# Residual rows loaded straight into a three-deep x2 row ring, with a new order of the second projection's units and a new overlay of the weight area

A Trainium2 kernel in raw Bass for eight cores, reviewed for correctness before it was run.

## The reference

~~~python
import numpy as np
import jax
import jax.numpy as jnp
def _softmax(x, axis=-1):
    return jax.nn.softmax(x, axis=axis)
def _gelu(x):
    return jax.nn.gelu(x, approximate=True)
def _silu(x):
    return jax.nn.silu(x)
def _sigmoid(x):
    return jax.nn.sigmoid(x)
def _layernorm(x, axis=-1, eps=1e-5):
    m = jnp.mean(x, axis=axis, keepdims=True)
    v = jnp.var(x, axis=axis, keepdims=True)
    return (x - m) / jnp.sqrt(v + eps)
def _scatter_add(tgt, idx, src, axis=0):
    return tgt.at[idx].add(src)
def _segment_sum(src, seg, n):
    return jax.ops.segment_sum(src, seg, n)
kernel_name = 'mk_seq_preln_d1_jaxref_2048_1550b5'
def setup_inputs(seed: int = 0):
    np.random.seed(seed)
    _w = jnp.asarray
    def _L0_attn_setup():
        import math
        import jax, jax.numpy as jnp
        import numpy as np
        B, S, D, H, DH = (2, 2048, 2048, 16, 128)
        def _alibi_slopes(n):
            def pow2(m):
                start = 2 ** (-2 ** (-(math.log2(m) - 3)))
                return [start * start ** i for i in range(m)]
            if math.log2(n).is_integer():
                return pow2(n)
            c = 2 ** math.floor(math.log2(n))
            return pow2(c) + _alibi_slopes(2 * c)[0::2][:n - c]
        def _alibi_mask(n_heads, q_len, kv_len):
            slopes = jnp.asarray(np.array(_alibi_slopes(n_heads), dtype=np.float32))
            bias = slopes[:, None, None] * jnp.arange(kv_len, dtype=jnp.float32)[None, None, :]
            i = jnp.arange(q_len)[:, None]
            j = jnp.arange(kv_len)[None, :]
            causal = jnp.where(j > i, -jnp.inf, 0.0).astype(jnp.float32)
            return causal[None, :, :] + bias
        key = jax.random.key(seed)
        k1, k2, k3, k4, k5 = jax.random.split(key, 5)
        scale = 1.0 / math.sqrt(D)
        return {'resid_pre': jax.random.normal(k1, (B, S, D), dtype=jnp.float32), 'Wq': jax.random.normal(k2, (H * DH, D), dtype=jnp.float32) * scale, 'Wk': jax.random.normal(k3, (H * DH, D), dtype=jnp.float32) * scale, 'Wv': jax.random.normal(k4, (H * DH, D), dtype=jnp.float32) * scale, 'Wo': jax.random.normal(k5, (D, H * DH), dtype=jnp.float32) * scale}
    _L0_attn_in = _L0_attn_setup()
    def _L0_ffn_setup():
        import jax, jax.numpy as jnp
        import numpy as np
        K = 2
        SCALING = 16.0 / 16.0
        key = jax.random.key(seed)
        ks = jax.random.split(key, 7)
        B, T, D, O, E, R = (2, 4096, 2048, 2048, 8, 16)
        return {'x': jax.random.normal(ks[0], (B, T, D), dtype=jnp.float32), 'W': jax.random.normal(ks[1], (O, D), dtype=jnp.float32) * (1.0 / np.sqrt(D)), 'b': jax.random.normal(ks[2], (O,), dtype=jnp.float32) * 0.02, 'lora_A': jax.random.normal(ks[3], (E, R, D), dtype=jnp.float32) * (1.0 / np.sqrt(D)), 'lora_B': jax.random.normal(ks[4], (E, O, R), dtype=jnp.float32) * 0.02, 'gate_w': jax.random.normal(ks[5], (E, D), dtype=jnp.float32) * 0.02, 'gate_b': jax.random.normal(ks[6], (E,), dtype=jnp.float32) * 0.02}
    _L0_ffn_in = _L0_ffn_setup()
    _d = {
        "L0_attn_resid_pre": _L0_attn_in["resid_pre"],
        "L0_attn_Wq": _L0_attn_in["Wq"],
        "L0_attn_Wk": _L0_attn_in["Wk"],
        "L0_attn_Wv": _L0_attn_in["Wv"],
        "L0_attn_Wo": _L0_attn_in["Wo"],
        "L0_ffn_W": _L0_ffn_in["W"],
        "L0_ffn_b": _L0_ffn_in["b"],
        "L0_ffn_lora_A": _L0_ffn_in["lora_A"],
        "L0_ffn_lora_B": _L0_ffn_in["lora_B"],
        "L0_ffn_gate_w": _L0_ffn_in["gate_w"],
        "L0_ffn_gate_b": _L0_ffn_in["gate_b"],
    }
    _x0 = _d["L0_attn_resid_pre"]
    _d["L0_attn_resid_pre"] = jax.random.normal(jax.random.fold_in(jax.random.key(seed), 1), (16, 2048, 2048), dtype=_x0.dtype)
    del _x0
    return _d
def reference(L0_attn_resid_pre, L0_attn_Wq, L0_attn_Wk, L0_attn_Wv, L0_attn_Wo, L0_ffn_W, L0_ffn_b, L0_ffn_lora_A, L0_ffn_lora_B, L0_ffn_gate_w, L0_ffn_gate_b):
    def _L0_attn_ref(resid_pre, Wq, Wk, Wv, Wo):
        import math
        import jax, jax.numpy as jnp
        import numpy as np
        B, S, D, H, DH = (2, 2048, 2048, 16, 128)
        def _alibi_slopes(n):
            def pow2(m):
                start = 2 ** (-2 ** (-(math.log2(m) - 3)))
                return [start * start ** i for i in range(m)]
            if math.log2(n).is_integer():
                return pow2(n)
            c = 2 ** math.floor(math.log2(n))
            return pow2(c) + _alibi_slopes(2 * c)[0::2][:n - c]
        def _alibi_mask(n_heads, q_len, kv_len):
            slopes = jnp.asarray(np.array(_alibi_slopes(n_heads), dtype=np.float32))
            bias = slopes[:, None, None] * jnp.arange(kv_len, dtype=jnp.float32)[None, None, :]
            i = jnp.arange(q_len)[:, None]
            j = jnp.arange(kv_len)[None, :]
            causal = jnp.where(j > i, -jnp.inf, 0.0).astype(jnp.float32)
            return causal[None, :, :] + bias
        b, s, d = resid_pre.shape
        q = (resid_pre @ Wq.T).reshape(b, s, H, DH)
        k = (resid_pre @ Wk.T).reshape(b, s, H, DH)
        v = (resid_pre @ Wv.T).reshape(b, s, H, DH)
        scores = jnp.einsum('bqhd,bkhd->bhqk', q, k) / math.sqrt(DH)
        scores = jnp.clip(scores, -1024.0, 1024.0)
        scores = scores + _alibi_mask(H, s, s)[None]
        attn = jax.nn.softmax(scores.astype(jnp.float32), axis=-1).astype(q.dtype)
        z = jnp.einsum('bhqk,bkhd->bqhd', attn, v)
        out = jnp.einsum('bqhd,ohd->bqo', z, Wo.reshape(d, H, DH))
        return out
    def _L0_ffn_ref(x, W, b, lora_A, lora_B, gate_w, gate_b):
        import jax, jax.numpy as jnp
        import numpy as np
        K = 2
        SCALING = 16.0 / 16.0
        orig_shape = x.shape
        D = orig_shape[-1]
        O = W.shape[0]
        x_flat = x.reshape(-1, D)
        base = x_flat @ W.T + b
        logits = x_flat @ gate_w.T + gate_b
        topk_logits, topk_idx = jax.lax.top_k(logits, K)
        gates = jax.nn.softmax(topk_logits, axis=-1)
        xA = jnp.einsum('nd,erd->ner', x_flat, lora_A)
        delta_all = jnp.einsum('ner,eor->neo', xA, lora_B)
        delta_topk = jnp.take_along_axis(delta_all, topk_idx[:, :, None], axis=1)
        lora_update = jnp.sum(delta_topk * gates[:, :, None], axis=1)
        out = base + SCALING * lora_update
        return out.reshape(*orig_shape[:-1], O)
    x = L0_attn_resid_pre
    x = x + _L0_attn_ref(_layernorm(x, axis=-1), L0_attn_Wq, L0_attn_Wk, L0_attn_Wv, L0_attn_Wo)
    x = x + _L0_ffn_ref(_layernorm(x, axis=-1), L0_ffn_W, L0_ffn_b, L0_ffn_lora_A, L0_ffn_lora_B, L0_ffn_gate_w, L0_ffn_gate_b)
    return x
~~~

## The kernel before

This version passed the check below.

Parts that the change does not touch are left out, as marked.

~~~python
import math
from contextlib import ExitStack
import numpy as np
import concourse.bass as bass
import concourse.mybir as mybir
from concourse.bass_utils import run_bass_kernel_spmd
F32 = mybir.dt.float32
BF16 = mybir.dt.bfloat16
AF = mybir.ActivationFunctionType
ALU = mybir.AluOpType
AX = mybir.AxisListType
P = 128
D = 2048
NH = 16
DH = 128
NDC = 16
NT = 16
SEQL = 2048
NSEQ = 2
NCORES = 8
SLOPES = [2.0 ** (-0.5 * (h + 1)) for h in range(NH)]
DK = [min(15, int(136.0 / (128.0 * s)) + 1) for s in SLOPES]
HALF_HEADS = (0, 1)
CHUNK_HEADS = (2, 3)
PAIR_HEADS = (4, 5)
GROUP_HEADS = tuple(range(6, 16))
VS = 130
LAG = 2
ZR = 3
BSLOT = 12
BFILL = 12
NB = 64
_bias_off = {}
_c = 0
for _h in range(NH):
    _bias_off[_h] = _c
    _c += {0: (DK[_h] + 1) * 2, 1: (DK[_h] + 1) * 2, 2: DK[_h] + 1, 3: DK[_h] + 1,
           4: DK[_h] + 2, 5: DK[_h] + 2}.get(_h, 16)
CST_IOTA8 = _c; _c += 8
CST_EPS = _c; _c += 1
CST_MHALF = _c; _c += 1
CST_NCOL = _c
# ... lines 43 to 63 left out
SPANS = [head_spans(h) for h in range(NH)]
SPAN0 = [sum(len(SPANS[k]) for k in range(h)) for h in range(NH + 1)]
ALL = [(h, k) + SPANS[h][k] for h in range(NH) for k in range(len(SPANS[h]))]
NSP = len(ALL)
MASKED = []
# ... lines 69 to 72 left out
NQT = NH * NT
def step_groups(h):
    out = []
    if h < 0:
        for i in range(NT):
            out.append(("v", 0, i))
            if i >= 4 and i % 2 == 0 and i < 14:
                out.append(("q" if i % 4 == 0 else "k", 0, i // 4 - 1))
        return out + [("k", 0, 2), ("q", 0, 3), ("k", 0, 3)]
    if h == NH - 1:
# ... lines 83 to 87 left out
    if h // 2 + 1 < NH // 2:
        out += [("v", h // 2 + 1, 8 * (h % 2) + i) for i in range(4 if h == NH - 3 else 8)]
    if h + 1 < NH:
        for g in range(4 if h + 1 < NH - 2 else 3):
            out += [("q", h + 1, g), ("k", h + 1, g)]
        if h + 1 == NH - 1:
            out.pop()
    else:
        out += [("b", n // 4, n % 4) for n in range(BFILL)]
    return out
def later_groups():
    return [("b", n // 4, n % 4) for n in range(BFILL, NB)] + [("c", n, 0) for n in range(NB)]
GROUPS = {h: step_groups(h) for h in range(-1, NH)}
XB = 6
FIRST_WEIGHTS = {2: "wv", 7: "wq", 9: "wk"}
GROUP0 = {h: sum(len(GROUPS[k]) for k in range(-1, h)) for h in range(-1, NH + 1)}
PLACE = {grp: GROUP0[h] + n for h in range(-1, NH) for n, grp in enumerate(GROUPS[h])}
PLACE.update({grp: GROUP0[NH] + n for n, grp in enumerate(later_groups())})
NU = len(PLACE)
def unit_b(s, b):
    return NU * s + PLACE[("b", b // 4, b % 4)]
def unit_c(s, c):
    return NU * s + PLACE[("c", c, 0)]
def ln_first(s, i):
    return 16 * s + i
def ln_second(s, i):
    return 32 + 16 * s + i
def first_groups(i):
    n = next(k for k, grp in enumerate(GROUPS[-1]) if grp == ("v", 0, i))
    last = next((k for k, grp in enumerate(GROUPS[-1]) if grp == ("v", 0, i + 1)), len(GROUPS[-1]))
    return n, last
def slot_cuts(h):
    cost = []
    for (kind, _, _) in GROUPS[h]:
        cost += [1 if kind == "v" else 2] * NDC
    n, total, cuts, done, k = len(SPANS[h]), sum(cost), [], 0, 0
    if h < NH - 1:
        due = [total * (j + 1) / n for j in range(n)]
    else:
        own = 2 * NDC * sum(kind != "b" for (kind, _, _) in GROUPS[h])
        due = [own * (j + 1) / BSLOT for j in range(BSLOT)]
        due += [own + (total - own - 2 * NDC) * (j + 1) / (n - BSLOT) for j in range(n - BSLOT)]
        due += [total - NDC, total]
    for j in range(len(due)):
        while k < len(cost) and done < due[j]:
            done += cost[k]
            k += 1
        cuts.append(k)
    return cuts
CUTS = [slot_cuts(h) for h in range(NH)]
def slot_work(t):
    h = ALL[min(t, NSP - 1)][0]
    k = t - SPAN0[h]
    m0, m1 = 0 if k == 0 else CUTS[h][k - 1], CUTS[h][k]
    return h, m0, m1, range(m0 // NDC, m1 // NDC)
SLOT_OF = {GROUPS[_h][_n]: _t for _t in range(NSP + LAG) for (_h, _m0, _m1, _ends) in [slot_work(_t)]
           for _n in _ends}
def c_unit(c):
    k, j = c // 16, c % 16
    og = (j // 4 + 2) % 4 if k == 3 else j // 4
    return 4 * k + j % 4, og
XA_AT = {4 * _i + 15: _i for _i in range(NT)}
WT_AT = {(82 + _i % 4 if _i >= 12 else 16 * (_i // 4) + 30 + _i % 4): _i for _i in range(NT)}
NX_LOAD = {15 * _j: _j for _j in range(NT)}
NX_STAT = {15 * _j + 10 + _k: (_j, _k) for _j in range(NT) for _k in range(4)}
NX_RSTD = {15 * _j + 15: _j for _j in range(NT)}
NX_NORM = {15 * _j + 16 + _k: (_j, _k) for _j in range(NT) for _k in range(4)}
NX_TURN = {15 * _j + 21: _j for _j in range(NT)}
NX_SAVE = {15 * _j + 26: _j for _j in range(NT)}
assert max(NX_SAVE) < SPAN0[8]
Z_DONE, Z_TURN = {}, {}
for _n, (_h, _k, _c2, _q0, _q1) in enumerate(ALL):
    if _c2 % 4 == 3 and _q0 == _c2:
        if _h < NH - 1:
            Z_DONE[_n + LAG] = (_h, _c2 // 4)
        else:
            Z_TURN.update({_t: _c2 // 4 for _t in range(_n + LAG + 1, NSP)
                           if ALL[_t][3] == 4 * (_c2 // 4) + 6 and ALL[_t][4] == ALL[_t][3] + 1})
assert all(_t - SPAN0[NH - 1] < BSLOT for _t, _g in Z_TURN.items() if _g == 0) and len(Z_TURN) == 3
B_DONE = {SLOT_OF[("b", _n // 4, _n % 4)] + 1: _n for _n in range(BFILL - 1)}
_row = {_n // 4: _t for _t, _n in B_DONE.items() if _n % 4 == 3}
ROW_SCALE = {_row[_i]: _i for _i in range(2)}
ROW_NORM = {_row[_i] + 1 + _k: (_i, _k) for _i in range(2) for _k in range(4)}
ROW_TURN = {_row[_i] + 7: _i for _i in range(2)}
assert max(ROW_NORM) < NSP and max(ROW_TURN) < NSP + LAG
WO_LOAD = {SLOT_OF[("k", NH - 1, _q)]: _q for _q in range(4)}
CONVERT = (4, 13, 16, 26, 30)
def z_ring(s, h, g):
    return 4 * ((NH - 1) * s + h) + g
class Sems:
    NAMES = ("pp_mm", "pp_ev", "sc_mm", "clip", "mask", "exp", "av_mm",
             "rcp", "zn", "zx0", "zx1", "zx2", "ones", "bn", "st", "lnv", "rs", "neg", "nmr", "ap",
             "tp_mm", "tp_cp", "tz_mm", "tz_cp",
             "xq0", "xq1", "xt0", "xt1", "xs0", "xs1", "xr0", "xr1", "xr2", "xr3",
             "mt0", "mt1", "xa_mm", "gate", "gexp", "wx", "wt_mm", "wt_cp", "cst", "cstb", "lag", "fbx0", "fbx1", "fbx2", "fbx3", "fbz", "fba",
             "xl0", "xl1", "xl2", "xl3", "xl4", "xl5", "warm", "xc0", "xc1", "xc2", "xc3", "x2s0", "x2s1",
             "wob", "wfb", "wv", "wq", "wk", "bt",
             "wol0", "wol1", "wol2", "wol3", "wfl0", "wfl1", "wfl2", "wfl3",
             ) + tuple(f"{n}{i}" for n in ("cc", "os") for i in range(8))
    def __init__(self, nc, es):
        self.all = {n: es.enter_context(nc.semaphore("s_" + n)) for n in self.NAMES}
    def __getitem__(self, name):
        return self.all[name]
def overlay(nc, es, hold, nbytes, *sets):
    out = {}
    for tensors in sets:
        with ExitStack() as st:
            for name, cols, dt in tensors:
                out[name] = st.enter_context(nc.sbuf_tensor(name + "t", [P, cols], dt))
    es.enter_context(nc.sbuf_tensor(hold, [P, nbytes // 2], BF16))
    return out
def build_program():
    nc = bass.Bass("TRN2", target_bir_lowering=False)
    D_ = {}
    for name, shape in (("x", [NSEQ, NT, P, D]), ("wq", [NH, P, NDC, DH]),
# ... lines 203 to 206 left out
        D_[name] = nc.dram_tensor(name, shape, F32, kind="ExternalInput")
    D_["x2"] = nc.dram_tensor("x2d", [NSEQ, NT, P, D], F32, kind="Internal")
    D_["xr"] = nc.dram_tensor("xrd", [4, P, NDC * 512], BF16, kind="Internal")
    D_["wob"] = nc.dram_tensor("wobd", [4, P, NDC * 512], BF16, kind="Internal")
    D_["wfb"] = nc.dram_tensor("wfbd", [4, P, NDC * 512], BF16, kind="Internal")
    D_["out"] = nc.dram_tensor("out", [NSEQ, NT, P, D], F32, kind="ExternalOutput")
    es = ExitStack()
    with es:
        S = Sems(nc, es)
        B = {}
        def sbuf(name, cols, dt):
            return es.enter_context(nc.sbuf_tensor(name + "t", [P, cols], dt))
# ... lines 219 to 225 left out
             ("Zp2", 4096, BF16), ("na0", D, BF16), ("na1", D, BF16),
             ("Zp3", 4096, BF16), ("nt0", D, BF16), ("nt1", D, BF16)],
            [("fbz", D, F32), ("Zc", NDC * 256, BF16)] + [(f"dx{i}", 512, F32) for i in range(8)]))
        B.update(overlay(
            nc, es, "A_", 65536,
            [("QT1", SEQL, BF16), ("KT1", SEQL, BF16), ("va0", NT * 2 * VS, BF16),
             ("va1", NT * 2 * VS, BF16)] + [(f"sp{i}", 512, F32) for i in range(3)]
            + [("zr2", 512, BF16), ("A12", (32768 - 30976) // 2 - 512, BF16), ("wv", NDC * 256, BF16),
               ("wq", NDC * DH, BF16), ("wk", NDC * DH, BF16), ("QT0", SEQL, BF16),
               ("KT0", SEQL, BF16)] + [(f"xc{i}", 512, F32) for i in range(4)],
            [("A01", 16384, BF16), ("x2r0", D, F32), ("x2r1", D, F32),
             ("xm0", D, BF16), ("xm1", D, BF16)],
            [("wf", 4 * NDC * 512, BF16)]))
        B.update(overlay(nc, es, "R_", 4096, [(f"pr{i}", 512, BF16) for i in range(4)],
                         [("bt", D, BF16)]))
        for i in range(2):
            B[f"zr{i}"] = sbuf(f"zr{i}t", 512, BF16)
        for i in range(4):
            B[f"wl{i}"] = sbuf(f"wl{i}", 128, BF16)
        B["wxT"] = [B[f"wl{i % 12}"][:, :] if i % 12 < 4 else
                    B[f"zr{i % 12 // 4 - 1}"][:, i % 4 * 128:(i % 4 + 1) * 128] for i in range(NT)]
        B["wxa"] = [sbuf(f"wxa{i}", 128, BF16) for i in range(4)]
        B["cst"] = sbuf("cstt", CST_NCOL, F32)
        B["idb"] = sbuf("idbt", P, BF16)
        B["lag"] = sbuf("lagt", NDC * 136, BF16)
        B["gb"] = sbuf("gbt", 8, F32)
        B["gt"] = sbuf("gtt", 188, F32)
        B["zc"] = sbuf("zc", 4, F32)
        B["bs"] = [sbuf(f"bs{i}", 24, F32) for i in range(2)]
        B["mv"] = [sbuf(f"mv{i}", 6, F32) for i in range(2)]
        for n in ("pp", "ps"):
            B[n] = [es.enter_context(nc.psum_tensor(f"{n}{i}", [P, 512], F32)) for i in range(2)]
        B["pz"] = [es.enter_context(nc.psum_tensor(f"pz{i}", [P, 512], F32)) for i in range(4)]
# ... lines 259 to 269 left out
    return nc
def sync_program(e, B, D_, S):
    e.dma_start(B["cst"][:, :], D_["cst"].ap()).then_inc(S["cst"], 16)
    e.dma_start(B["gb"][:, :], D_["gb"].ap()).then_inc(S["cst"], 16)
    def z_transpose(s, h, g):
        r = z_ring(s, h, g)
        e.wait_ge(S["zn"], NQT * s + 16 * h + 4 * g + 4)
        e.dma_start(bass.AP(B["zT"], g * NDC * 512 + h * 512, [[4 * NDC * 512, P], [128, 4], [1, 128]]),
                    B[f"zr{r % ZR}"][:, :], transpose=True).then_inc(S[f"zx{r % ZR}"], 16)
    def load_residual(s, b):
        if b >= 4:
            e.wait_ge(S["pp_ev"], unit_b(s, b - 4) + 1)
        e.dma_start(B[f"xc{b % 4}"][:, :],
                    D_["x"].ap()[s][b // 4][:, b % 4 * 512:(b % 4 + 1) * 512]
                    ).then_inc(S[f"xc{b % 4}"], 16)
    def second_transpose(s, i):
        e.wait_ge(S["ap"], ln_second(s, i) + 1)
        e.wait_ge(S["pp_mm"], unit_b(s, 4 * i + 3) + 1)
        e.dma_start(transposed_out(B["zT"], i), B[f"xm{i % 2}"][:, :],
                    transpose=True).then_inc(S[f"mt{i % 2}"], 16)
    for s in range(NSEQ):
        for t in range(NSP + LAG):
            if t in Z_DONE:
                h, g = Z_DONE[t]
# ... lines 294 to 296 left out
                if s == 0 and h == 8 and g == 0:
                    for b in range(2):
                        e.wait_ge(S[f"xs{b}"], 16 * 8)
                z_transpose(s, h, g)
            if t in WO_LOAD:
                q = WO_LOAD[t]
                if s == 0 and q == 0:
                    e.wait_ge(S["wob"], 256)
                e.wait_ge(S["pp_mm"], NU * s + PLACE[("k", NH - 1, q)] + 1)
                load_quarter(e, B["wo"], D_["wob"], q, S[f"wol{q}"])
            if s == 0 and t in NX_LOAD:
                j = NX_LOAD[t]
                e.wait_ge(S["ap"], 16 if j < 2 else 16 + j - 1)
                e.dma_start(B[f"xq{j % 2}"][:, :], D_["x"].ap()[1][j]).then_inc(S[f"xq{j % 2}"], 16)
            if s == 0 and t in NX_TURN:
                j = NX_TURN[t]
                e.wait_ge(S["ap"], 16 + j + 1)
                if j >= 2:
                    e.wait_ge(S[f"xs{j % 2}"], 16 * (j // 2))
                e.dma_start(B[f"nt{j % 2}"][:, :].rearrange("p (c t) -> p c t", t=128),
                            B[f"na{j % 2}"][:, :], transpose=True).then_inc(S[f"xt{j % 2}"], 16)
            if s == 0 and t in NX_SAVE:
                j = NX_SAVE[t]
                e.wait_ge(S[f"xt{j % 2}"], 16 * (j // 2 + 1))
                e.dma_start(D_["xr"].ap()[j // 4][:, j % 4 * D:(j % 4 + 1) * D],
                            B[f"nt{j % 2}"][:, :]).then_inc(S[f"xs{j % 2}"], 16)
            if t == SPAN0[NH - 1]:
                for b in range(4):
                    load_residual(s, b)
            if t in B_DONE:
                load_residual(s, B_DONE[t] + 4)
            if t in ROW_TURN:
                second_transpose(s, ROW_TURN[t])
        for b in range(BFILL + 3, NB):
            load_residual(s, b)
            if b % 4 == 1:
                second_transpose(s, (b - 9) // 4)
        second_transpose(s, 14)
        for c in range(NB):
            i, og = c_unit(c)
            if c == 0:
                e.wait_ge(S["pp_mm"], unit_b(s, NB - 4) + 1)
            for q in {2: (0,), 6: (1,), 8: (2, 3)}.get(c, ()):
                e.wait_ge(S["pp_mm"], unit_b(s, NB - 3) + 1)
                e.dma_start(B["fbx"][:, q * 512:(q + 1) * 512],
                            D_["fb"].ap()[:, q * 512:(q + 1) * 512]).then_inc(S[f"fbx{q}"], 16)
            if c == 8:
                second_transpose(s, 15)
            if c == 32:
                e.wait_ge(S["pp_mm"], unit_c(s, 16))
                e.dma_start(B["fbz"][:, :], D_["fb"].ap()).then_inc(S["fbz"], 16)
            if c == 48:
                e.wait_ge(S["pp_mm"], unit_c(s, 32))
            if c >= 8:
                e.wait_ge(S[f"os{c % 8}"], 16 * (8 * s + c // 8))
            e.wait_ge(S[f"x2s{i % 2}"], 16 * (8 * s + i // 2 + 1))
            e.dma_start(c_chunk(B, c), D_["x2"].ap()[s][i][:, og * 512:(og + 1) * 512]
                        ).then_inc(S[f"cc{c % 8}"], 16)
    for b in range(8):
        e.wait_ge(S[f"os{b}"], 16 * 16)
def transposed_out(t, i):
    return bass.AP(t, (i // 4) * NDC * 512 + (i % 4) * 128, [[4 * NDC * 512, P], [512, NDC], [1, 128]])
def c_chunk(B, c):
    return B[f"{'cx' if c < 48 else 'dx'}{c % 8}"][:, :]
def ones_columns(B, k):
    return bass.AP(B[f"va{k}"], 128, [[NT * 2 * VS, P], [VS, 2 * NT], [1, 1]])
def load_first_weights(e, B, D_, S, names=("wv", "wq", "wk")):
    for w in names:
        e.dma_start(B[w][:, :], D_[w].ap()[0].rearrange("p c o -> p (c o)")).then_inc(S[w], 16)
def load_x(e, i, B, D_, S):
    if i >= XB:
        e.wait_ge(S["ap"], i - XB + 1)
    e.dma_start(B[f"xb{i % XB}"][:, :], D_["x"].ap()[0][i]).then_inc(S[f"xl{i % XB}"], 16)
def add_bias(e, s, c, B, S):
    i, og = c_unit(c)
    fb = B["fbx" if c < 48 else "fbz"]
    e.wait_ge(S[f"cc{c % 8}"], 16 * (8 * s + c // 8 + 1))
    if c < 16 and c % 4 == 0:
        e.wait_ge(S[f"fbx{og}"], 16 * (s + 1))
    if c == 48:
        e.wait_ge(S["fbz"], 16 * (s + 1))
    e.tensor_tensor(c_chunk(B, c), c_chunk(B, c), fb[:, og * 512:(og + 1) * 512],
                    ALU.add).then_inc(S["fba"], 1)
def load_quarter(e, out, src, q, sem):
    for k in range(4):
        e.dma_start(out[:, q * 8192 + k * 2048:q * 8192 + (k + 1) * 2048],
                    src.ap()[q][:, k * 2048:(k + 1) * 2048]).then_inc(sem, 16)
def pool_program(e, B, D_, S):
    e.memset(B["gt"][:, 176:177], 0.0).then_inc(S["warm"], 1)
    for i in range(NT):
        load_x(e, i, B, D_, S)
# ... lines 388 to 395 left out
    for s in range(NSEQ):
# ... lines 397 to 400 left out
            e.wait_ge(S["wfb"], 256)
        for k in range(8):
            e.wait_ge(S["pp_mm"], unit_b(s, 12 + 5 * k))
            e.dma_start(B["wf"][:, k * 2048:(k + 1) * 2048],
                        D_["wfb"].ap()[k // 4][:, k % 4 * 2048:(k % 4 + 1) * 2048]
                        ).then_inc(S[f"wfl{k // 4}"], 16)
        for c in range(NB):
            add_bias(e, s, c, B, S)
            if c == 3:
                for b in range(2):
                    e.wait_ge(S[f"x2s{b}"], 16 * (8 * s + 8))
                e.wait_ge(S["ap"], ln_second(s, NT - 1) + 1)
                load_quarter(e, B["wf"], D_["wfb"], 2, S["wfl2"])
            if c == 7:
                for b in range(2):
                    e.wait_ge(S[f"mt{b}"], 16 * (8 * s + 8))
                e.wait_ge(S["pp_ev"], unit_b(s, NB - 1) + 1)
                load_quarter(e, B["wf"], D_["wfb"], 3, S["wfl3"])
            if s == 0 and c in (20, 30):
                for b in range(2):
                    e.wait_ge(S[f"xs{b}"], 16 * 8)
                q = c // 10
                load_quarter(e, B["xnT"], D_["xr"], q, S[f"xr{q}"])
            if s == 0 and c == 55:
                for b in range(8):
                    e.wait_ge(S[f"os{b}"], 16 * 6)
                e.wait_ge(S["fba"], 48)
                load_quarter(e, B["xnT"], D_["xr"], 0, S["xr0"])
                load_quarter(e, B["xnT"], D_["xr"], 1, S["xr1"])
            if s == 0 and c == 59:
                e.wait_ge(S["pp_mm"], unit_c(0, 52))
                load_first_weights(e, B, D_, S)
        if s == 0:
            e.wait_ge(S["pp_mm"], unit_c(0, NB - 1) + 1)
            for k in range(2):
                e.memset(ones_columns(B, k), 1.0).then_inc(S["ones"], 1)
    e.wait_ge(S["wv"], 16 * (NH // 2) * NSEQ)
    for w in ("wq", "wk"):
        e.wait_ge(S[w], 16 * NH * NSEQ)
def attn_pool(e, s, fill, B, D_, S):
    done = NU * s
    for h in range(NH):
        if h == 0:
            e.wait_ge(S["pp_mm"], done + PLACE[("v", 0, NT - 1)] + 1)
            e.dma_start(B["wv"][:, :],
                        D_["wv"].ap()[1].rearrange("p c o -> p (c o)")).then_inc(S["wv"], 16)
            for w in ("wq", "wk"):
                e.wait_ge(S["pp_mm"], done + PLACE[(w[1], 0, 3)] + 1)
                e.dma_start(B[w][:, :],
                            D_[w].ap()[1].rearrange("p c o -> p (c o)")).then_inc(S[w], 16)
        if s == 0 and h == 1:
            e.dma_start(B["lag"][:, :], D_["lag"].ap()).then_inc(S["lag"], 16)
        for k, (c, q0, q1) in enumerate(SPANS[h]):
# ... lines 454 to 464 left out
            for n in slot_work(sp)[3]:
                kind, x, y = GROUPS[h][n]
                if kind == "v" and y == NT - 1 and x + 1 < NH // 2:
                    e.wait_ge(S["pp_mm"], done + GROUP0[h] + n + 1)
                    e.dma_start(B["wv"][:, :],
                                D_["wv"].ap()[x + 1].rearrange("p c o -> p (c o)")).then_inc(S["wv"], 16)
                if kind in ("q", "k") and y == 3 and x + 1 < NH:
                    e.wait_ge(S["pp_mm"], done + GROUP0[h] + n + 1)
                    e.dma_start(B["w" + kind][:, :],
                                D_["w" + kind].ap()[x + 1].rearrange("p c o -> p (c o)")
                                ).then_inc(S["w" + kind], 16)
def norm_scale(e, n, B, S):
# ... lines 477 to 484 left out
    e.activation(mv[:, 5:6], mv[:, 4:5], AF.Identity, scale=mv[:, 3:4]).then_inc(S["nmr"], 1)
def norm(e, n, src, dst, B, S):
    mv = B["mv"][n % 2]
    norm_scale(e, n, B, S)
# ... lines 489 to 491 left out
def first_evict(e, n, B, S):
    kind, x, y = GROUPS[-1][n]
    pp = B["pp"][n % 2]
    e.wait_ge(S["pp_mm"], n + 1)
    if kind == "v":
        out = bass.AP(B["va0"], y * 2 * VS, [[NT * 2 * VS, P], [VS, 2], [1, 128]])
        e.activation(out, pp[:, 0:256].rearrange("p (h d) -> p h d", d=128), AF.Identity).then_inc(S["pp_ev"], 1)
    elif kind == "q":
        e.activation(B["QT0"][:, y * 512:(y + 1) * 512], pp[:, :], AF.Identity,
                     scale=1.0 / math.sqrt(DH)).then_inc(S["pp_ev"], 1)
    else:
        e.activation(B["KT0"][:, y * 512:(y + 1) * 512], pp[:, :], AF.Identity).then_inc(S["pp_ev"], 1)
def norm_quarter(e, n, k, src, dst, B, S):
    mv = B["mv"][n % 2]
# ... lines 506 to 511 left out
def next_norm(e, sp, B, S):
    if sp in NX_RSTD:
        norm_scale(e, ln_first(1, NX_RSTD[sp]), B, S)
    if sp in NX_NORM:
        j, k = NX_NORM[sp]
        n = ln_first(1, j)
        if k == 0:
            if j < 2:
                e.wait_ge(S["tp_mm"], 4 * NT)
            else:
                e.wait_ge(S[f"xt{j % 2}"], 16 * (j // 2))
        norm_quarter(e, n, k, B[f"xq{j % 2}"], B[f"na{j % 2}"], B, S)
def gate_exp(e, s, g, B, S):
    m = 4 * s + g
    e.wait_ge(S["warm"], 2)
    e.wait_ge(S["gate"], GATE_N * m + GATE_EXP)
    e.activation(B["gt"][:, 176:180], B["gt"][:, 172:176], AF.Exp).then_inc(S["gexp"], 1)
def scalar_program(e, B, D_, S):
    e.wait_ge(S["warm"], 1)
    e.activation(B["gt"][:, 177:178], B["gt"][:, 176:177], AF.Exp).then_inc(S["warm"], 1)
    e.wait_ge(S["cst"], 32)
    for i in range(NT + 3):
        n, last = first_groups(i - 3) if i >= 3 else (0, 0)
        if n < last:
            first_evict(e, n, B, S)
        if i < NT:
            if i >= 4:
                e.wait_ge(S["tp_mm"], 4 * (i - 3))
            norm(e, ln_first(0, i), B[f"xb{i % XB}"], B[f"xn{i % 4}"], B, S)
        for m in range(n + 1, last):
            first_evict(e, m, B, S)
    for s in range(NSEQ):
        for sp, (h, k, c, q0, q1) in enumerate(ALL):
# ... lines 545 to 547 left out
            for col, w, bcol in span_pieces(h, c, q0, q1):
                x = e.activation(B[f"pr{sp % 4}"][:, col:col + w], B[f"sp{sp % 3}"][:, col:col + w],
                                 AF.Exp, bias=B["cst"][:, bcol:bcol + 1])
            x.then_inc(S["exp"], 1)
            if s == 0:
                next_norm(e, sp, B, S)
            if sp in ROW_SCALE:
                i = ROW_SCALE[sp]
                e.wait_ge(S["pp_ev"], unit_b(s, 4 * i + 3) + 1)
                e.dma_start(D_["x2"].ap()[s][i], B[f"x2r{i}"][:, :]).then_inc(S[f"x2s{i}"], 16)
                norm_scale(e, ln_second(s, i), B, S)
            if sp in ROW_NORM:
                i, n = ROW_NORM[sp]
                norm_quarter(e, ln_second(s, i), n, B[f"x2r{i}"], B[f"xm{i}"], B, S)
        for i in range(2, NT):
            if i in (6, 10, 14):
                gate_exp(e, s, i // 4 - 1, B, S)
            e.wait_ge(S["pp_ev"], unit_b(s, 4 * i + 3) + 1)
            e.dma_start(D_["x2"].ap()[s][i], B[f"x2r{i % 2}"][:, :]).then_inc(S[f"x2s{i % 2}"], 16)
            e.wait_ge(S[f"mt{i % 2}"], 16 * (8 * s + i // 2))
            norm(e, ln_second(s, i), B[f"x2r{i % 2}"], B[f"xm{i % 2}"], B, S)
        for c in range(NB):
            if c == 11:
                gate_exp(e, s, 3, B, S)
            i, og = c_unit(c)
            e.wait_ge(S["pp_ev"], unit_c(s, c) + 1)
            e.dma_start(D_["out"].ap()[s][i][:, og * 512:(og + 1) * 512],
                        c_chunk(B, c)).then_inc(S[f"os{c % 8}"], 16)
def chunk_stats(e, n, k, src, B, S):
    if k == 0 and n >= 2:
        e.wait_ge(S["st"], n - 1)
    x = e.bn_stats(B["bs"][n % 2][:, 6 * k:6 * k + 6], src)
# ... lines 580 to 585 left out
def evict(e, s, h, n, B, S):
    kind, x, y = GROUPS[h][n]
    if kind == "b":
        b_evict(e, s, 4 * x + y, B, S)
        return
    g = NU * s + GROUP0[h] + n
    pp = B["pp"][g % 2]
    e.wait_ge(S["pp_mm"], g + 1)
    if kind == "v":
        out = bass.AP(B[f"va{x % 2}"], y * 2 * VS, [[NT * 2 * VS, P], [VS, 2], [1, 128]])
        e.tensor_copy(out, pp[:, 0:256]).then_inc(S["pp_ev"], 1)
    elif kind == "q":
        e.tensor_scalar(B[f"QT{x % 2}"][:, y * 512:(y + 1) * 512], pp[:, :], 1.0 / math.sqrt(DH),
                        None, ALU.mult).then_inc(S["pp_ev"], 1)
    else:
        e.tensor_copy(B[f"KT{x % 2}"][:, y * 512:(y + 1) * 512],
                      pp[:, :]).then_inc(S["pp_ev"], 1)
def z_evict(e, s, g, bank, B, S):
    e.wait_ge(S["tz_mm"], 4 * s + g + 1)
    z = g * NDC * 512 + (NH - 1) * 512
    e.tensor_copy(B["zT"][:, z:z + 512], B["pst"][bank][:, 512:1024]).then_inc(S["tz_cp"], 1)
def b_evict(e, s, b, B, S):
    i, og, g = b // 4, b % 4, unit_b(s, b)
    row = B[f"x2r{i % 2}"]
    e.wait_ge(S["pp_mm"], g + 1)
    e.wait_ge(S[f"xc{og}"], 16 * (16 * s + i + 1))
    if og == 0 and i >= 2:
        e.wait_ge(S[f"x2s{i % 2}"], 16 * (8 * s + i // 2))
        e.wait_ge(S["ap"], ln_second(s, i - 2) + 1)
    e.tensor_tensor(row[:, og * 512:(og + 1) * 512], B["pp"][g % 2][:, :], B[f"xc{og}"][:, :],
                    ALU.add).then_inc(S["pp_ev"], 1)
    e.wait_ge(S["pp_ev"], g + 1)
    chunk_stats(e, ln_second(s, i), og, row[:, og * 512:(og + 1) * 512], B, S)
def c_evict(e, s, c, B, S):
    g = unit_c(s, c)
    e.wait_ge(S["pp_mm"], g + 1)
    e.wait_ge(S["fba"], NB * s + c + 1)
    e.tensor_tensor(c_chunk(B, c), B["pp"][g % 2][:, :], c_chunk(B, c),
                    ALU.add).then_inc(S["pp_ev"], 1)
GATE_EXP = 13
GATE_N = 18
def gate_logits(e, s, i, B, S):
# ... lines 628 to 632 left out
    x = e.tensor_tensor(B["gt"][:, 8 * (i % 4):8 * (i % 4) + 8], B["pz"][i % 4][:, 128:136],
                        B["gb"][:, :], ALU.add)
    if i % 4 == 3:
        x.then_inc(S["gate"], 1)
G_GL, G_EQ, G_FIRST, G_SECOND, G_REST = 0, 32, 64, 96, 128
G_M1, G_M2, G_LOW, G_D, G_EX, G_DEN, G_P1 = 160, 164, 168, 172, 176, 180, 184
def gates_top(e, s, g, B, S):
# ... lines 640 to 661 left out
    e.scalar_tensor_tensor(mat(rest), mat(first), -1e30, mat(gl), ALU.mult,
                           ALU.add).then_inc(S["gate"], 1)
    e.wait_ge(S["gate"], n + 7)
    e.tensor_reduce(col(m2), mat(rest), AX.X, ALU.max).then_inc(S["gate"], 1)
# ... lines 666 to 675 left out
def gates_weigh(e, s, g, B, S):
# ... lines 677 to 685 left out
    e.wait_ge(S["gexp"], 4 * s + g + 1)
    e.tensor_scalar(col(den), col(ex), 1.0, None, ALU.add).then_inc(S["gate"], 1)
    e.wait_ge(S["gate"], n + 14)
    e.reciprocal(col(p1), col(den)).then_inc(S["gate"], 1)
    e.tensor_tensor(mat(second), mat(second), vec(ex), ALU.mult).then_inc(S["gate"], 1)
    e.wait_ge(S["gate"], n + 16)
    e.tensor_tensor(mat(first), mat(first), mat(second), ALU.add).then_inc(S["gate"], 1)
    e.wait_ge(S["gate"], n + 17)
    e.tensor_tensor(mat(first), mat(first), vec(p1), ALU.mult).then_inc(S["gate"], 1)
# ... lines 695 to 700 left out
def beside_vector(e, s, u, B, S):
    if u in XA_AT:
        gate_logits(e, s, XA_AT[u], B, S)
        if XA_AT[u] % 4 == 3:
            gates_top(e, s, XA_AT[u] // 4, B, S)
    if u - 1 in XA_AT and XA_AT[u - 1] % 4 == 3:
        gates_weigh(e, s, XA_AT[u - 1] // 4, B, S)
    if u in WT_AT:
        i = WT_AT[u]
        e.wait_ge(S["wt_mm"], 16 * s + i + 1)
        e.tensor_copy(B["wxT"][i], B["pzt"][i % 4][:, 512:640]).then_inc(S["wt_cp"], 1)
def vector_program(e, B, D_, S):
    def first_stats(i):
# ... lines 714 to 718 left out
    for i in range(NT):
        if i == 4:
            first_stats(i + 2)
        for g in range(4):
            e.wait_ge(S["tp_mm"], 4 * i + g + 1)
            e.tensor_copy(B["xnT"][:, i * D + g * 512:i * D + (g + 1) * 512],
                          B["ptp"][g][:, 0:512]).then_inc(S["tp_cp"], 1)
        ahead = 2 if i < 4 else 3
        if i + ahead < NT:
            first_stats(i + ahead)
    e.wait_ge(S["cst"], 32)
    e.wait_ge(S["pp_ev"], len(GROUPS[-1]))
    for s in range(NSEQ):
        if s:
            for n in range(len(GROUPS[-1])):
                evict(e, s, -1, n, B, S)
        attn_vector(e, s, B, S)
        for b in range(BFILL, NB):
            beside_vector(e, s, b, B, S)
            b_evict(e, s, b, B, S)
            if b == BFILL:
                z_evict(e, s, 3, 0, B, S)
        for c in range(NB):
            beside_vector(e, s, 64 + c, B, S)
            c_evict(e, s, c, B, S)
def attn_vector(e, s, B, S):
    def z_norm(h, qt, sp):
# ... lines 746 to 752 left out
        if qt == 12 and h == NH - 1:
            e.wait_ge(S["tz_mm"], 4 * s + 1)
        e.tensor_scalar(B[f"zr{r % ZR}"][:, (qt % 4) * 128:(qt % 4 + 1) * 128],
                        B["pz"][qt % 4][:, 0:128], B["zc"][:, qt % 4:qt % 4 + 1], None, ALU.mult).then_inc(S["zn"], 1)
    for t in range(NSP + LAG):
# ... lines 758 to 789 left out
def z_turn(e, s, g, bank, B, S):
    e.wait_ge(S["zn"], NQT * s + 16 * (NH - 1) + 4 * g + 4)
    zr = B[f"zr{z_ring(s, NH - 1, g) % ZR}"]
    for j in range(4):
        r = e.transpose(B["pst"][bank][:, 512 + j * 128:512 + (j + 1) * 128],
                        zr[:, j * 128:(j + 1) * 128], B["idb"][:, :])
    r.then_inc(S["tz_mm"], 1)
def b_matmul(e, s, b, dc, B, S):
    i, og, g = b // 4, b % 4, unit_b(s, b)
    if dc == 0:
        e.wait_ge(S["pp_ev"], g - 1)
        if i == 0:
            e.wait_ge(S[f"wol{og}"], 64 * (s + 1))
        if og == 0:
            for h in range(NH):
                wait_z(e, s, h, i // 4, S)
    z = (i // 4) * NDC * 512 + dc * 512 + (i % 4) * 128
    r = e.matmul(B["pp"][g % 2][:, :], B["zT"][:, z:z + 128],
                 B["wo"][:, og * 8192 + dc * 512:og * 8192 + (dc + 1) * 512],
                 start=(dc == 0), stop=(dc == NDC - 1))
    if dc == NDC - 1:
        r.then_inc(S["pp_mm"], 1)
def c_matmuls(e, s, c, B, S):
    i, og = c_unit(c)
    g = unit_c(s, c)
    pp = B["pp"][g % 2]
    e.wait_ge(S["pp_ev"], g - 1)
    if i % 4 == 0:
        e.wait_ge(S[f"wfl{og}"], 64 * (s + 1))
    wait_second(e, s, i, S)
    for dc in range(NDC):
        z = (i // 4) * NDC * 512 + dc * 512 + (i % 4) * 128
        e.matmul(pp[:, :], B["zT"][:, z:z + 128],
                 B["wf"][:, og * 8192 + dc * 512:og * 8192 + (dc + 1) * 512],
                 start=(dc == 0), stop=False)
    if c == 0:
        e.wait_ge(S["bt"], 16 * (s + 1))
    e.wait_ge(S["wt_cp"], 16 * s + i + 1)
    e.matmul(pp[:, :], B["wxT"][i], B["bt"][:, og * 512:(og + 1) * 512],
             start=False, stop=True).then_inc(S["pp_mm"], 1)
def beside_tensor(e, s, u, B, S):
    if u in XA_AT:
        i = XA_AT[u]
        wait_second(e, s, i, S)
        if i < 4:
            e.wait_ge(S["zn"], NQT * (s + 1))
        else:
            e.wait_ge(S["wt_cp"], 16 * s + i - 3)
        for dc in range(NDC):
# ... lines 839 to 841 left out
        x.then_inc(S["xa_mm"], 1)
    if u in WT_AT:
        i = WT_AT[u]
        e.wait_ge(S["wx"], 16 * s + i + 1)
        e.transpose(B["pzt"][i % 4][:, 512:640], B["wxa"][i % 4][:, :],
                    B["idb"][:, :]).then_inc(S["wt_mm"], 1)
def tensor_program(e, B, D_, S):
    waited = {"v": -1, "q": -1, "k": -1}
    def project(s, h, m):
        n, dc = m // NDC, m % NDC
        kind, x, y = GROUPS[h][n]
        if kind == "b":
            b_matmul(e, s, 4 * x + y, dc, B, S)
            return
        g = NU * s + GROUP0[h] + n
        pp = B["pp"][g % 2]
        if dc == 0:
# ... lines 859 to 862 left out
            if waited[kind] != (s, x):
                e.wait_ge(S["w" + kind], 16 * ((NH // 2 if kind == "v" else NH) * s + x + 1))
                waited[kind] = (s, x)
            if g >= 2:
                e.wait_ge(S["pp_ev"], g - 1)
        if kind == "v":
            o = y * D + dc * 128
# ... lines 870 to 874 left out
        if dc == NDC - 1:
            r.then_inc(S["pp_mm"], 1)
    e.wait_ge(S["cstb"], 16)
    for i in range(NT + 1):
# ... lines 879 to 908 left out
def attn_tensor(e, s, project, B, S):
    def av(sp):
# ... lines 911 to 915 left out
        if k == 0 or SPANS[h][k - 1][1] // 4 != q0 // 4:
            e.wait_ge(S["pp_ev"], NU * s + PLACE[("v", h // 2, q0 // 4 * 4 + 3)] + 1)
        if k == 0:
            e.wait_ge(S["ones"], 2 * s + 2)
# ... lines 920 to 931 left out
    for t in range(NSP + LAG):
        if t < NSP:
            h, k, c, q0, q1 = ALL[t]
            w = (q1 - q0 + 1) * 128
            if k == 0 or SPANS[h][k - 1][1] // 4 != q0 // 4:
                e.wait_ge(S["pp_ev"], NU * s + PLACE[("k", h, q0 // 4)] + 1)
            if t >= 2:
                e.wait_ge(S["clip"], NSP * s + t - 1)
# ... lines 940 to 1020 left out
~~~

## The change

The residual is now loaded by whole rows straight into the x2 row buffers, and the Wo eviction adds PSUM onto the row in place. This replaces the four 512-column `xc` chunks and gives three rows in flight instead of two. The second projection runs eight rows per weight quarter, in the order og 0, 1, 2, 3 for rows 0–7 and 2, 3, 0, 1 for rows 8–15. Late weight quarters therefore get more time, and the next sequence's first weights can load earlier. The LoRA gate work of the last rows moves later, and four more `wl` tiles keep their transposed weights apart from those of rows 0–3.

~~~diff
--- before.py
+++ after.py
@@ -115,8 +115,10 @@
 def first_groups(i):
     n = next(k for k, grp in enumerate(GROUPS[-1]) if grp == ("v", 0, i))
     last = next((k for k, grp in enumerate(GROUPS[-1]) if grp == ("v", 0, i + 1)), len(GROUPS[-1]))
     return n, last
+def row_count(s, i):
+    return 16 * (len(range(i % 3, NT, 3)) * s + i // 3 + 1)
 def slot_cuts(h):
     cost = []
     for (kind, _, _) in GROUPS[h]:
         cost += [1 if kind == "v" else 2] * NDC
@@ -143,12 +145,11 @@
 SLOT_OF = {GROUPS[_h][_n]: _t for _t in range(NSP + LAG) for (_h, _m0, _m1, _ends) in [slot_work(_t)]
            for _n in _ends}
 def c_unit(c):
     k, j = c // 16, c % 16
-    og = (j // 4 + 2) % 4 if k == 3 else j // 4
-    return 4 * k + j % 4, og
-XA_AT = {4 * _i + 15: _i for _i in range(NT)}
-WT_AT = {(82 + _i % 4 if _i >= 12 else 16 * (_i // 4) + 30 + _i % 4): _i for _i in range(NT)}
+    return 8 * (k // 2) + j % 8, (0, 2, 2, 0)[k] + j // 8
+XA_AT = {{13: 71, 14: 77, 15: 83}.get(_i, 4 * _i + 15): _i for _i in range(NT)}
+WT_AT = {(88 + _i % 4 if _i >= 12 else 16 * (_i // 4) + 30 + _i % 4): _i for _i in range(NT)}
 NX_LOAD = {15 * _j: _j for _j in range(NT)}
 NX_STAT = {15 * _j + 10 + _k: (_j, _k) for _j in range(NT) for _k in range(4)}
 NX_RSTD = {15 * _j + 15: _j for _j in range(NT)}
 NX_NORM = {15 * _j + 16 + _k: (_j, _k) for _j in range(NT) for _k in range(4)}
@@ -179,9 +180,9 @@
              "rcp", "zn", "zx0", "zx1", "zx2", "ones", "bn", "st", "lnv", "rs", "neg", "nmr", "ap",
              "tp_mm", "tp_cp", "tz_mm", "tz_cp",
              "xq0", "xq1", "xt0", "xt1", "xs0", "xs1", "xr0", "xr1", "xr2", "xr3",
              "mt0", "mt1", "xa_mm", "gate", "gexp", "wx", "wt_mm", "wt_cp", "cst", "cstb", "lag", "fbx0", "fbx1", "fbx2", "fbx3", "fbz", "fba",
-             "xl0", "xl1", "xl2", "xl3", "xl4", "xl5", "warm", "xc0", "xc1", "xc2", "xc3", "x2s0", "x2s1",
+             "xl0", "xl1", "xl2", "xl3", "xl4", "xl5", "warm", "xw0", "xw1", "xw2", "x2s0", "x2s1", "x2s2",
              "wob", "wfb", "wv", "wq", "wk", "bt",
              "wol0", "wol1", "wol2", "wol3", "wfl0", "wfl1", "wfl2", "wfl3",
              ) + tuple(f"{n}{i}" for n in ("cc", "os") for i in range(8))
     def __init__(self, nc, es):
@@ -231,20 +232,20 @@
             [("QT1", SEQL, BF16), ("KT1", SEQL, BF16), ("va0", NT * 2 * VS, BF16),
              ("va1", NT * 2 * VS, BF16)] + [(f"sp{i}", 512, F32) for i in range(3)]
             + [("zr2", 512, BF16), ("A12", (32768 - 30976) // 2 - 512, BF16), ("wv", NDC * 256, BF16),
                ("wq", NDC * DH, BF16), ("wk", NDC * DH, BF16), ("QT0", SEQL, BF16),
-               ("KT0", SEQL, BF16)] + [(f"xc{i}", 512, F32) for i in range(4)],
-            [("A01", 16384, BF16), ("x2r0", D, F32), ("x2r1", D, F32),
-             ("xm0", D, BF16), ("xm1", D, BF16)],
+               ("KT0", SEQL, BF16), ("A3", 4096, BF16)],
+            [("A01", 16384, BF16), ("x2r1", D, F32), ("x2r2", D, F32),
+             ("xm0", D, BF16), ("xm1", D, BF16), ("x2r0", D, F32)],
             [("wf", 4 * NDC * 512, BF16)]))
         B.update(overlay(nc, es, "R_", 4096, [(f"pr{i}", 512, BF16) for i in range(4)],
                          [("bt", D, BF16)]))
         for i in range(2):
             B[f"zr{i}"] = sbuf(f"zr{i}t", 512, BF16)
-        for i in range(4):
+        for i in range(8):
             B[f"wl{i}"] = sbuf(f"wl{i}", 128, BF16)
-        B["wxT"] = [B[f"wl{i % 12}"][:, :] if i % 12 < 4 else
-                    B[f"zr{i % 12 // 4 - 1}"][:, i % 4 * 128:(i % 4 + 1) * 128] for i in range(NT)]
+        B["wxT"] = [B[f"wl{i // 8 * 4 + i % 4}"][:, :] if i // 4 in (0, 3) else
+                    B[f"zr{i // 4 - 1}"][:, i % 4 * 128:(i % 4 + 1) * 128] for i in range(NT)]
         B["wxa"] = [sbuf(f"wxa{i}", 128, BF16) for i in range(4)]
         B["cst"] = sbuf("cstt", CST_NCOL, F32)
         B["idb"] = sbuf("idbt", P, BF16)
         B["lag"] = sbuf("lagt", NDC * 136, BF16)
@@ -275,14 +276,13 @@
         r = z_ring(s, h, g)
         e.wait_ge(S["zn"], NQT * s + 16 * h + 4 * g + 4)
         e.dma_start(bass.AP(B["zT"], g * NDC * 512 + h * 512, [[4 * NDC * 512, P], [128, 4], [1, 128]]),
                     B[f"zr{r % ZR}"][:, :], transpose=True).then_inc(S[f"zx{r % ZR}"], 16)
-    def load_residual(s, b):
-        if b >= 4:
-            e.wait_ge(S["pp_ev"], unit_b(s, b - 4) + 1)
-        e.dma_start(B[f"xc{b % 4}"][:, :],
-                    D_["x"].ap()[s][b // 4][:, b % 4 * 512:(b % 4 + 1) * 512]
-                    ).then_inc(S[f"xc{b % 4}"], 16)
+    def load_row(s, i):
+        if i >= 3:
+            e.wait_ge(S["ap"], ln_second(s, i - 3) + 1)
+            e.wait_ge(S[f"x2s{i % 3}"], row_count(s, i - 3))
+        e.dma_start(B[f"x2r{i % 3}"][:, :], D_["x"].ap()[s][i]).then_inc(S[f"xw{i % 3}"], 16)
     def second_transpose(s, i):
         e.wait_ge(S["ap"], ln_second(s, i) + 1)
         e.wait_ge(S["pp_mm"], unit_b(s, 4 * i + 3) + 1)
         e.dma_start(transposed_out(B["zT"], i), B[f"xm{i % 2}"][:, :],
@@ -302,8 +302,10 @@
                 q = WO_LOAD[t]
                 if s == 0 and q == 0:
                     e.wait_ge(S["wob"], 256)
                 e.wait_ge(S["pp_mm"], NU * s + PLACE[("k", NH - 1, q)] + 1)
+                if q == 3:
+                    load_row(s, 2)
                 load_quarter(e, B["wo"], D_["wob"], q, S[f"wol{q}"])
             if s == 0 and t in NX_LOAD:
                 j = NX_LOAD[t]
                 e.wait_ge(S["ap"], 16 if j < 2 else 16 + j - 1)
@@ -320,37 +322,34 @@
                 e.wait_ge(S[f"xt{j % 2}"], 16 * (j // 2 + 1))
                 e.dma_start(D_["xr"].ap()[j // 4][:, j % 4 * D:(j % 4 + 1) * D],
                             B[f"nt{j % 2}"][:, :]).then_inc(S[f"xs{j % 2}"], 16)
             if t == SPAN0[NH - 1]:
-                for b in range(4):
-                    load_residual(s, b)
-            if t in B_DONE:
-                load_residual(s, B_DONE[t] + 4)
+                e.wait_ge(S["pp_mm"], NU * s + PLACE[("v", NH // 2 - 1, NT - 1)] + 1)
+                load_row(s, 0)
+                load_row(s, 1)
             if t in ROW_TURN:
                 second_transpose(s, ROW_TURN[t])
-        for b in range(BFILL + 3, NB):
-            load_residual(s, b)
-            if b % 4 == 1:
-                second_transpose(s, (b - 9) // 4)
-        second_transpose(s, 14)
+                load_row(s, ROW_TURN[t] + 3)
+        for i in range(2, NT - 1):
+            second_transpose(s, i)
+            if i + 3 < NT:
+                load_row(s, i + 3)
         for c in range(NB):
             i, og = c_unit(c)
             if c == 0:
                 e.wait_ge(S["pp_mm"], unit_b(s, NB - 4) + 1)
-            for q in {2: (0,), 6: (1,), 8: (2, 3)}.get(c, ()):
+            for q in {2: (0,), 6: (1,), 10: (2, 3)}.get(c, ()):
                 e.wait_ge(S["pp_mm"], unit_b(s, NB - 3) + 1)
                 e.dma_start(B["fbx"][:, q * 512:(q + 1) * 512],
                             D_["fb"].ap()[:, q * 512:(q + 1) * 512]).then_inc(S[f"fbx{q}"], 16)
             if c == 8:
                 second_transpose(s, 15)
-            if c == 32:
-                e.wait_ge(S["pp_mm"], unit_c(s, 16))
+            if c == 42:
+                e.wait_ge(S["pp_mm"], unit_c(s, 32))
                 e.dma_start(B["fbz"][:, :], D_["fb"].ap()).then_inc(S["fbz"], 16)
-            if c == 48:
-                e.wait_ge(S["pp_mm"], unit_c(s, 32))
             if c >= 8:
                 e.wait_ge(S[f"os{c % 8}"], 16 * (8 * s + c // 8))
-            e.wait_ge(S[f"x2s{i % 2}"], 16 * (8 * s + i // 2 + 1))
+            e.wait_ge(S[f"x2s{i % 3}"], row_count(s, i))
             e.dma_start(c_chunk(B, c), D_["x2"].ap()[s][i][:, og * 512:(og + 1) * 512]
                         ).then_inc(S[f"cc{c % 8}"], 16)
     for b in range(8):
         e.wait_ge(S[f"os{b}"], 16 * 16)
@@ -370,9 +369,9 @@
 def add_bias(e, s, c, B, S):
     i, og = c_unit(c)
     fb = B["fbx" if c < 48 else "fbz"]
     e.wait_ge(S[f"cc{c % 8}"], 16 * (8 * s + c // 8 + 1))
-    if c < 16 and c % 4 == 0:
+    if c < 32 and c % 8 == 0:
         e.wait_ge(S[f"fbx{og}"], 16 * (s + 1))
     if c == 48:
         e.wait_ge(S["fbz"], 16 * (s + 1))
     e.tensor_tensor(c_chunk(B, c), c_chunk(B, c), fb[:, og * 512:(og + 1) * 512],
@@ -406,16 +405,16 @@
                         ).then_inc(S[f"wfl{k // 4}"], 16)
         for c in range(NB):
             add_bias(e, s, c, B, S)
             if c == 3:
-                for b in range(2):
-                    e.wait_ge(S[f"x2s{b}"], 16 * (8 * s + 8))
-                e.wait_ge(S["ap"], ln_second(s, NT - 1) + 1)
+                for i in (NT - 3, NT - 2):
+                    e.wait_ge(S[f"x2s{i % 3}"], row_count(s, i))
+                e.wait_ge(S["ap"], ln_second(s, NT - 2) + 1)
                 load_quarter(e, B["wf"], D_["wfb"], 2, S["wfl2"])
             if c == 7:
                 for b in range(2):
                     e.wait_ge(S[f"mt{b}"], 16 * (8 * s + 8))
-                e.wait_ge(S["pp_ev"], unit_b(s, NB - 1) + 1)
+                e.wait_ge(S[f"x2s{(NT - 1) % 3}"], row_count(s, NT - 1))
                 load_quarter(e, B["wf"], D_["wfb"], 3, S["wfl3"])
             if s == 0 and c in (20, 30):
                 for b in range(2):
                     e.wait_ge(S[f"xs{b}"], 16 * 8)
@@ -426,10 +425,10 @@
                     e.wait_ge(S[f"os{b}"], 16 * 6)
                 e.wait_ge(S["fba"], 48)
                 load_quarter(e, B["xnT"], D_["xr"], 0, S["xr0"])
                 load_quarter(e, B["xnT"], D_["xr"], 1, S["xr1"])
-            if s == 0 and c == 59:
-                e.wait_ge(S["pp_mm"], unit_c(0, 52))
+            if s == 0 and c == 47:
+                e.wait_ge(S["pp_mm"], unit_c(0, 40))
                 load_first_weights(e, B, D_, S)
         if s == 0:
             e.wait_ge(S["pp_mm"], unit_c(0, NB - 1) + 1)
             for k in range(2):
@@ -553,22 +552,22 @@
                 next_norm(e, sp, B, S)
             if sp in ROW_SCALE:
                 i = ROW_SCALE[sp]
                 e.wait_ge(S["pp_ev"], unit_b(s, 4 * i + 3) + 1)
-                e.dma_start(D_["x2"].ap()[s][i], B[f"x2r{i}"][:, :]).then_inc(S[f"x2s{i}"], 16)
+                e.dma_start(D_["x2"].ap()[s][i], B[f"x2r{i}"][:, :]).then_inc(S[f"x2s{i % 3}"], 16)
                 norm_scale(e, ln_second(s, i), B, S)
             if sp in ROW_NORM:
                 i, n = ROW_NORM[sp]
                 norm_quarter(e, ln_second(s, i), n, B[f"x2r{i}"], B[f"xm{i}"], B, S)
         for i in range(2, NT):
             if i in (6, 10, 14):
                 gate_exp(e, s, i // 4 - 1, B, S)
             e.wait_ge(S["pp_ev"], unit_b(s, 4 * i + 3) + 1)
-            e.dma_start(D_["x2"].ap()[s][i], B[f"x2r{i % 2}"][:, :]).then_inc(S[f"x2s{i % 2}"], 16)
+            e.dma_start(D_["x2"].ap()[s][i], B[f"x2r{i % 3}"][:, :]).then_inc(S[f"x2s{i % 3}"], 16)
             e.wait_ge(S[f"mt{i % 2}"], 16 * (8 * s + i // 2))
-            norm(e, ln_second(s, i), B[f"x2r{i % 2}"], B[f"xm{i % 2}"], B, S)
+            norm(e, ln_second(s, i), B[f"x2r{i % 3}"], B[f"xm{i % 2}"], B, S)
         for c in range(NB):
-            if c == 11:
+            if c == 19:
                 gate_exp(e, s, 3, B, S)
             i, og = c_unit(c)
             e.wait_ge(S["pp_ev"], unit_c(s, c) + 1)
             e.dma_start(D_["out"].ap()[s][i][:, og * 512:(og + 1) * 512],
@@ -605,16 +604,14 @@
     z = g * NDC * 512 + (NH - 1) * 512
     e.tensor_copy(B["zT"][:, z:z + 512], B["pst"][bank][:, 512:1024]).then_inc(S["tz_cp"], 1)
 def b_evict(e, s, b, B, S):
     i, og, g = b // 4, b % 4, unit_b(s, b)
-    row = B[f"x2r{i % 2}"]
+    row = B[f"x2r{i % 3}"]
     e.wait_ge(S["pp_mm"], g + 1)
-    e.wait_ge(S[f"xc{og}"], 16 * (16 * s + i + 1))
-    if og == 0 and i >= 2:
-        e.wait_ge(S[f"x2s{i % 2}"], 16 * (8 * s + i // 2))
-        e.wait_ge(S["ap"], ln_second(s, i - 2) + 1)
-    e.tensor_tensor(row[:, og * 512:(og + 1) * 512], B["pp"][g % 2][:, :], B[f"xc{og}"][:, :],
-                    ALU.add).then_inc(S["pp_ev"], 1)
+    if og == 0:
+        e.wait_ge(S[f"xw{i % 3}"], row_count(s, i))
+    e.tensor_tensor(row[:, og * 512:(og + 1) * 512], B["pp"][g % 2][:, :],
+                    row[:, og * 512:(og + 1) * 512], ALU.add).then_inc(S["pp_ev"], 1)
     e.wait_ge(S["pp_ev"], g + 1)
     chunk_stats(e, ln_second(s, i), og, row[:, og * 512:(og + 1) * 512], B, S)
 def c_evict(e, s, c, B, S):
     g = unit_c(s, c)
~~~

## The check

The check is the build for the chip, then a run in the instruction-level simulator with its race detector on. The run must end, and the outputs must be finite and agree with the reference within bounds. The ways it can end:

A. it passes
B. a data race: two accesses to the same memory (SBUF, PSUM or DRAM) that nothing orders, a PSUM bank conflict among them
C. a semaphore race: a wait that different increments can meet, or an increment or clear that is not ordered with a wait and can change what the wait sees
D. deadlock or hang: instructions wait on each other for ever, whether the build finds the cycle, the simulator stops, or the run times out
E. NaN or inf turns up in an output or on the way
F. wrong values: finite, but they differ from the reference by more than the check allows
G. a read of memory that was never written or still holds another tile's data, or an access out of bounds
H. the build refuses the kernel: no space, an operand or instruction that the hardware rules do not allow, or a check of the builder such as low-precision accumulation
I. the chip stops the program with an error

## The review, before the run

**Overlay A_ (byte offsets per partition).** In the attention set, `wv` is 32768–40960, `wq`/`wk` 40960–49152, `QT0`/`KT0` 49152–57344 and `A3` 57344–65536. In the row set, `x2r1` lies exactly on `wv`, `x2r2` on `wq`+`wk`, `xm0`/`xm1` on `QT0`/`KT0`, and `x2r0` on `A3`. Quarter 2 of `wf` is `x2r1`+`x2r2`. Quarter 3 is `xm0`+`xm1`+`x2r0`.

**First row loads.**
- `load_row(s, 1)` follows the wait on `PLACE[("v", NH // 2 - 1, NT - 1)] + 1`, the last reader of `wv`.
- `load_row(s, 2)` follows the `pp_mm` wait for k(15,3). It also needs q(15,3) to come earlier. The group list is hidden, but the old `wo` quarter-3 load over `xnT` needed the same order and passed.
- `load_row(s, 0)` falls on unused `A3`, or in s=1 on old `wf` quarter 3, whose readers precede the awaited `pp_mm`.

**Ring reuse.** Row i waits for `ap` of row i-3 and for `x2s{i % 3}` at `row_count(s, i - 3)`. The residues own 6, 5 and 5 rows, which `len(range(i % 3, NT, 3))` gives. Stores and loads on one semaphore are serialised by these waits, so no count is ambiguous. The statistics reads reach sync through `st` and `ap`, the same pattern that guards `xb`. Vector waits for `xw` at og 0, then adds in place with one PSUM input.

**Coverage of rows.** Rows 0 and 1 load at `SPAN0[15]`, row 2 at q == 3, rows 3 and 4 at `ROW_TURN`, and rows 5–15 in the loop over i = 2..12. Transposes 2–14 follow in that loop, and 15 comes at c == 8.

**Unit order.** k = 0,1 gives rows 0–7 with og 0,1,2,3. k = 2,3 gives rows 8–15 with og 2,3,0,1. Each pair occurs once.
- Quarter 2 of `wf` is last read at c = 39. The early weight load waits for `unit_c(0, 40)` and touches only 32768–49152.
- `fbz` and `dx` appear to lie over zT rows 0–7, last read at c = 31. Sync waits for `unit_c(s, 32)` at c == 42, before both.
- `fbx` quarters are awaited at c = 0, 8, 16, 24, exactly where og changes. They are issued at sync c = 2, 6, 10. Reaching sync c = 10 needs only the output of c = 2.

**Loads of wf quarters 2 and 3.** Quarter 2 waits for the stores of rows 13 and 14 and for `ap` of row 14, the last users of `x2r1` and `x2r2`. Quarter 3 waits for all `mt`, which implies `ap` of row 15, and for the store of row 15.

**Gates.** Rows 13–15 move to u = 71, 77, 83. Top-2 runs at u = 83 and the exp on ScalarE at c == 19, which is u = 83. The weighing is at u = 84 and the transposes at 88–91. Row 12 is first needed at c = 36, u = 100. ScalarE has issued outputs through c = 18 before it blocks, so no cycle forms. Row 15's transpose at sync c == 8 precedes that step's `os` wait.

**wxT.** Rows 0–3 are live to c = 27 and rows 12–15 are written at c = 24–27, so the extra `wl4`–`wl7` are needed and used. `zr0`/`zr1` are now read until c = 31 and c = 59. The next sequence's writes follow `pp_mm` waits beyond c = 63.

**Space.** Assuming the hidden zones are two of 65536 B, the total was about 211.3 kB, and 1024 B is added. That is about 212.4 kB against 212,992 B, the roughly 208 KiB usable that the Trainium skill's SBUF page gives. It fits, narrowly.

**Numerics.** The fp32 sums are the same as before.

**Least trust.** The start of `load_row(s, 2)` over `wq`/`wk` rests on a hidden group order, and the SBUF margin rests on hidden allocations.

Chances: A 0.87, B 0.05, C 0.01, D 0.02, E 0.005, F 0.01, G 0.005, H 0.025, I 0.005.

Forecast: A

## The result

The version passed the check. It also gave the right result on a Trainium2 chip.

## Which parts matter

Each of these was run through the same check:

- the change without its part at lines 410 to 431 (from `for b in range(2):`) of the kernel before: deadlocked ("DeadlockException: Deadlock detected! / simulate(): machine quiescent with 5 timeline(s) still parked — deadlock: /   core 0 I-13883: parked on SemWait { wait: SyncWait { sync_type: semaphore, id: 101, ant_name: Some("s_pp_ev"), wait_mode: sem_ge_imm, wait_value: Some(325), wait_reg: None }, receive_overhead_ns: 4 }")

## Why

**The one run with a part left out shows that Pool's drain count matters.** It kept the old Pool text of lines 410 to 431, including `e.wait_ge(S[f"x2s{b}"], 16 * (8 * s + 8))` at c == 3. In sequence 0 that asks 128 of `x2s0`. With the new ring, `x2s0` is raised only by rows 0, 3, 6, 9, 12 and 15, so it ends sequence 0 at 96, and `x2s1` ends at 80.

On Pool, `add_bias` for c = 3 comes before that wait and `add_bias` for c = 4 after it, so `fba` stops at 4. On Vector, `c_evict` for c = 3 comes before the one for c = 4, which needs `fba` at 5.

If each group is placed once, there are 128 v, 64 q, 64 k and 64 b units, so `unit_c(0, 0)` is 320. A `pp_ev` wait of 325 is then the eviction of c = 4. ScalarE asks for it before storing c = 4. TensorE asks for the same value before c = 6, through `e.wait_ge(S["pp_ev"], g - 1)`. The message does not say which of the two I-13883 is. Sync would stop at c = 12 on `os4`. That makes five engines, as in "5 timeline(s) still parked".

**Why the full change holds.**
- Row counts. `16 * (len(range(i % 3, NT, 3)) * s + i // 3 + 1)` allows for residues owning 6, 5 and 5 rows. A fixed 5 would make the sequence 1 wait for row 0 equal 96. Sequence 0 already reaches that, so the eviction could run before the load (not run).
- Row reuse. `load_row` waits for `ap` and for `x2s` of row i - 3, so the normalisation and the store have both finished with the buffer.
- Quarter 2 of `wf` covers `x2r1` and `x2r2`. These last hold rows 13 and 14, and Pool waits for both stores and for `ap` of row 14. Quarter 3 covers `xm0`, `xm1` and `x2r0`. The `mt` waits cover all transposes, and therefore `ap` of row 15. `row_count(s, NT - 1)` covers its store.
- Early weights. Under the new `c_unit`, quarter 2 is last read at c = 39, and `e.wait_ge(S["pp_mm"], unit_c(0, 40))` covers exactly that. The same order also follows another way: Sync's load for c = 47 waits on `os7` for the store of c = 39, and `add_bias` for c = 47 on Pool waits for that load. Under the old unit order this wait would not have been enough.
- `wxT`. Rows 0 to 3 are read up to c = 24 to 27, and rows 12 to 15 are copied at u = 88 to 91, which is the same span. The copy waits only for `wt_mm`, so the old sharing of `wl0` to `wl3` would let the two meet if TensorE issues the transpose for a u before the matmuls of the same c. That order is in lines left out. `wl4` to `wl7` separate them (not run).
- Gates. The exp at c == 19 on ScalarE matches the top-2 step at u = 83 on Vector.

**Not settled.** Only one part was left out in a run, and it held three edits: the two quarter waits and the early weight load. The run stopped at the first of them, so it says nothing about the other two. The order of q and k for head 15, the place of `fbz` and `dx` over `zT`, and the exact SBUF total rest on lines left out. For those there are only the pass and the chip run.

## On a chip

The version also gave the right result on a Trainium2 chip, so correctness was not left to the simulator alone. That run, as reported, gives no timings, so whether the deeper row ring and the earlier weight loads save time is not shown.

## The review in hindsight

The forecast was right. The deciding step was checking the ring counts against their waits: "The residues own 6, 5 and 5 rows, which `len(range(i % 3, NT, 3))` gives", together with matching Pool's waits to the rows that last used each buffer. The run with Pool's old waits failed at just that kind of count.

There is one small slip. The review says "Reaching sync c = 10 needs only the output of c = 2". The `fbx` loads at c == 10 are issued before that trip's `os` wait. The last `os` wait before them is the one at c = 9, which needs the output of c = 1. The conclusion is unaffected, since the true need is weaker.

The two places given least trust, the start of `load_row(s, 2)` and the SBUF margin, both rested on lines left out. Both came out fine.

## What to carry to other kernels

When a ring changes depth, recompute every wait on its semaphores, on every engine, including those that only wait for the ring to drain. With 16 rows over three slots the counts are 6, 5 and 5 per sequence, so the old total of 8 was never reached in sequence 0, and the run that kept Pool's old wait for it deadlocked. To find the cause of such a hang, turn the reported wait value back into a unit and look for the engine that stopped feeding it. The engine named in the message may be only a victim.
